# A change to a kernel

A Trainium2 kernel in raw Bass. Each change is traced through the code before it is run; then its result is given, and at the end why.

## The inputs

From the reference program:

~~~python
kernel_name = 'mk_gnn_preln_d4_gnn_r32_a97d9e'
~~~

The reference program's inputs, by name, type and shape:

~~~text
x: float32 [50000, 128]
src: int32 [50000]
dst: int32 [50000]
edge_attr_128: float32 [50000, 128]
edge_attr_32: float32 [50000, 32]
edge_type_8: int32 [50000]
L0_gnn_W1: float32 [256, 128]
L0_gnn_b1: float32 [128]
L0_gnn_W2: float32 [128, 128]
L0_gnn_b2: float32 [128]
L1_gnn_Wk: float32 [128, 128]
L1_gnn_bk: float32 [128]
L1_gnn_Wv: float32 [128, 128]
L1_gnn_bv: float32 [128]
L1_gnn_Wo: float32 [128, 128]
L1_gnn_bo: float32 [128]
L1_gnn_bn1_g: float32 [128]
L1_gnn_bn1_b: float32 [128]
L1_gnn_W1: float32 [256, 128]
L1_gnn_b1: float32 [256]
L1_gnn_W2: float32 [128, 256]
L1_gnn_b2: float32 [128]
L1_gnn_bn2_g: float32 [128]
L1_gnn_bn2_b: float32 [128]
L2_gnn_W_node: float32 [128, 128]
L2_gnn_W_center_node: float32 [128, 128]
L2_gnn_W_concat_node: float32 [256, 128]
L2_gnn_W_edge: float32 [32, 128]
L2_gnn_ln_weight: float32 [128]
L2_gnn_ln_bias: float32 [128]
L3_gnn_weight: float32 [8, 128, 128]
L3_gnn_bias: float32 [128]
~~~

## The kernel

This version passes the check below. Parts that the changes do not touch are left out, as marked.

~~~python
from contextlib import ExitStack
import numpy as np
import concourse.bass as bass
from concourse import mybir
ALU = mybir.AluOpType
ACT = mybir.ActivationFunctionType
F32 = mybir.dt.float32
BF16 = mybir.dt.bfloat16
I32 = mybir.dt.int32
SP = mybir.EngineType.SP
AX = mybir.AxisListType
ACT_ENGINE = mybir.EngineType.Activation
P = 128
D = 128
TILES = 4
# ... lines 16 to 21 left out
SLOPE = (1.0 / 8.0 + 1.0 / 3.0) / 2.0
FAR = float(1 << 22)
LOW = 1e30
HALVES = 2
HALF = ROWS // HALVES
RUN_COLS = D + 2
# ... lines 28 to 61 left out
def live(j, steps):
    return not isinstance(j, int) or 0 <= j < steps
def begun(j):
    return not isinstance(j, int) or j >= 0
def moved(j, u, dmas=1):
    return (j - u % SLOTS) * (16 * dmas // SLOTS) + 16 * dmas
def all_moved(steps, u, dmas=1):
    return len(range(u, steps, SLOTS)) * 16 * dmas
def at(slots, u):
    return slots[u % len(slots)]
# ... lines 72 to 94 left out
def starts_of(nc, k, i, col, n, engine=SP):
# ... lines 96 to 121 left out
    def made(self, name, shape, n=2, dt=F32):
        return self.slots(n, name, shape, dt), self.sem(name + "_ready")
# ... lines 124 to 130 left out
class Norm:
# ... lines 132 to 139 left out
    def moments_of(self, dve, x, i, u):
        for t in range(TILES):
            last = dve.bn_stats(at(self.stats, u)[:, t, :], x[:, t, :])
        last.then_inc(self.stats_done, 1)
        dve.wait_ge(self.stats_done, i + 1)
        if begun(i - 4):
            dve.wait_ge(self.shift_done, i - 3)
        dve.sem_inc(self.turn, 1)
        for t in range(TILES):
            last = dve.bn_aggr(at(self.moments, u)[:, t, :], at(self.stats, u)[:, t, :])
        last.then_inc(self.moments_done, 1)
# ... lines 151 to 170 left out
    def apply(self, act, out, x, func, i, u):
        act.wait_ge(self.shift_done, i + 1)
        for t in range(TILES):
            last = act.activation(out[:, t, :], x[:, t, :], func, bias=at(self.shift, u)[:, t:t + 1],
                                  scale=at(self.rstd, u)[:, t:t + 1])
        return last
class Kept:
    def __init__(self, nc, ctx, size):
        def tile(name, shape, dt=F32):
            return ctx.enter_context(nc.sbuf_tensor(name, shape, dt))
        self.ident = tile("ident", [D, D])
# ... lines 182 to 207 left out
        self.b2_rep = tile("b2_rep", [P, TILES, D])
# ... lines 209 to 242 left out
def prepare(nc, size, a, scratch, out, k):
    S = size.steps
    with Phase(nc, "prep") as ph:
# ... lines 246 to 316 left out
        def _(sp):
# ... lines 318 to 336 left out
            for tile, src in ((k.b2_rep, a["L0_b2"]), (k.ln_w_rep, a["L2_ln_w"]), (k.ln_b_rep, a["L2_ln_b"]),
# ... lines 338 to 368 left out
        def _(pool):
            pool.memset(k.zero[:, :], 0.0).then_inc(zero_ready, 1)
            pool.memset(k.ident[:, :], 0.0).then_inc(consts, 1)
            pool.wait_ge(consts, 1)
            pool.affine_select(out=k.ident[:, :], in_=k.ident[:, :], compare_op=ALU.not_equal, fill=1.0, base=0,
# ... lines 374 to 389 left out
        def _(pe):
            pe.wait_ge(consts, 11)
            pe.wait_ge(lasts_ready, 1)
            pe.transpose(ps_a[0:32, 1, 0:S], totals[:, 0, :], k.ident[0:S, 0:S])
            pe.transpose(ps_a[0:32, 2, 0:S], totals[:, 1, :], k.ident[0:S, 0:S]).then_inc(lasts_turned, 1)
            pe.wait_ge(fronts_ready, 1)
            pe.transpose(ps_b[0:S, 0, 0:32], carried[:, 0, 0:S], k.ident[0:32, 0:32])
            pe.transpose(ps_b[0:S, 1, 0:32], carried[:, 1, 0:S], k.ident[0:32, 0:32]).then_inc(fronts_turned, 1)
            pe.wait_ge(lists_ready, 1)
            for t in range(TILES):
                pe.transpose(ps_a[:, t, 0:S], inv_deg[:, t * P:(t + 1) * P], k.ident[0:S, 0:S])
                pe.transpose(ps_c[:, t, 0:S], first_at[:, t * P:(t + 1) * P], k.ident[0:S, 0:S])
                pe.transpose(ps_e[:, t, 0:S], place_last[:, t * P:(t + 1) * P], k.ident[0:S, 0:S])
                pe.transpose(ps_f[:, t, 0:S], run_slot[:, t * P:(t + 1) * P], k.ident[0:S, 0:S])
                last_one = pe.transpose(ps_g[:, t, 0:S], tail[:, t * P:(t + 1) * P], k.ident[0:S, 0:S])
# ... lines 405 to 412 left out
        def _(dve):
# ... lines 414 to 477 left out
            for h in range(HALVES):
                half = slice(h * HALF, (h + 1) * HALF)
                dve.tensor_scalar(run_slot[:, half], runs[:, half], runs[:, h * HALF:h * HALF + 1], 1.0, ALU.subtract,
                                  ALU.add)
                end = dve.tensor_scalar(tail[:, half], runs[:, half], runs[:, (h + 1) * HALF - 1:(h + 1) * HALF], None,
# ... lines 483 to 493 left out
            done(dve.tensor_tensor(w2_plus_one[:, :], w2[:, :], k.ident[:, :], ALU.add))
# ... lines 495 to 528 left out
def mean_edges(nc, size, a, scratch, k):
    S = size.steps
    with Phase(nc, "e0") as ph:
# ... lines 532 to 535 left out
        x, x_in = ph.loaded("x", [P, TILES, D])
# ... lines 537 to 540 left out
        pick, pick_ready = ph.made("pick", [P, HALVES, 3 * P])
# ... lines 542 to 547 left out
        norm = Norm(ph, "norm")
        ps_t = ph.banks("t")
        ps_c = [ph.ps(f"c{h}", (P, HALVES, RUN_COLS)) for h in range(HALVES)]
        ps_m, ps_r = ph.banks("m"), ph.banks("r")
        block = ph.ctx.enter_context(nc.Block())
        @block.sync
        def _(sp):
# ... lines 555 to 559 left out
            def body(i, u):
                if live(i, S):
                    if begun(i - 4):
                        sp.wait_ge(at(x_in, u), moved(i - 4, u, TILES))
# ... lines 564 to 589 left out
        def _(pool):
            def body(i, u):
                if live(i, S):
# ... lines 593 to 596 left out
                    gather(pool, at(x, u), a["x"], at(idx, u), 0, at(x_in, u))
            each_step(body, S, 0)
        @block.vector
        def _(dve):
            def body(i, u):
# ... lines 602 to 613 left out
                if live(j, S):
# ... lines 615 to 617 left out
                    for t in range(TILES):
                        wide = P * (1 + t % HALVES)
                        ins = dve.tensor_scalar(at(pick, u - 9)[:, t // HALVES, P * (t % HALVES):P * (t % HALVES) + wide],
# ... lines 621 to 631 left out
                if live(j, S):
                    norm.scale_of(dve, j, u - 1, h_ready)
                if live(i, S):
                    dve.wait_ge(at(x_in, u), moved(i, u, TILES))
                    norm.moments_of(dve, at(x, u), i, u)
            each_step(body, S, 9)
        @block.scalar
        def _(act):
            def body(i, u):
                j = i - 1
                if live(j, S):
                    norm.std_of(act, k, j, u - 1)
                j = i - 11
                if live(j, S):
                    act.wait_ge(pack_done, j + 1)
                    if begun(j - 6):
                        act.wait_ge(placed, (j - 5) * HALVES * 16)
                    for b in range(HALVES):
                        ins = act.activation(at(packed, u - 11)[:, HALVES * b:HALVES * b + HALVES, :], ps_c[b][:, :, :],
                                             ACT.Copy)
                    ins.then_inc(packed_ready, 1)
                j = i - 4
                if live(j, S):
                    act.wait_ge(turned, j + 1)
                    if begun(j - 2):
                        act.wait_ge(msg_done, j - 1)
                    act.activation(at(ht, u)[:, :, :], at(ps_t, u)[:, :, :], ACT.Copy).then_inc(ht_ready, 1)
                j = i - 6
                if live(j, S):
                    act.wait_ge(msg_done, j + 1)
                    if begun(j - 2):
                        act.wait_ge(run_ready, j - 1)
                    act.activation(at(msg, u - 6)[:, :], flat(at(ps_m, u - 6)), ACT.Identity, bias=k.b1[:, :]
                                   ).then_inc(msg_ready, 1)
                j = i - 2
                if live(j, S):
                    if begun(j - 2):
                        act.wait_ge(turned, j - 1)
                    norm.apply(act, at(h, u - 2), at(x, u - 2), ACT.Relu, j, u - 2).then_inc(h_ready, 1)
            each_step(body, S, 11)
        @block.tensor
        def _(pe):
            def body(i, u):
                j = i - 5
                if live(j, S):
                    pe.wait_ge(at(edge_in, u - 5), moved(j, u - 5))
                    if begun(j - 2):
                        pe.wait_ge(msg_ready, j - 1)
                    pe.matmul(flat(at(ps_m, u - 5)), k.w1_edge[:, :], at(edge, u - 5)[:, :], start=True, stop=False)
                    pe.wait_ge(ht_ready, j + 1)
                    pe.matmul(flat(at(ps_m, u - 5)), k.w1_node[:, :], flat(at(ht, u - 5)), start=False, stop=True
                              ).then_inc(msg_done, 1)
                j = i - 8
                if live(j, S):
                    pe.wait_ge(run_ready, j + 1)
                    if begun(j - 2):
                        pe.wait_ge(res_ready, j - 1)
                    for t in range(TILES):
                        ins = pe.transpose(at(ps_r, u - 8)[:, t, :], at(run, u - 8)[:, t * P:(t + 1) * P], k.ident[:, :])
                    ins.then_inc(out_done, 1)
                j = i - 3
                if live(j, S):
                    pe.wait_ge(h_ready, j + 1)
                    if begun(j - 2):
                        pe.wait_ge(ht_ready, j - 1)
                    for t in range(TILES):
                        ins = pe.transpose(at(ps_t, u - 3)[:, t, :], at(h, u - 3)[:, t, :], k.ident[:, :])
                    ins.then_inc(turned, 1)
                j = i - 10
                if live(j, S):
                    pe.wait_ge(res_ready, j + 1)
                    pe.wait_ge(pick_ready, j + 1)
                    if begun(j - 1):
                        pe.wait_ge(packed_ready, j)
                    for b in range(HALVES):
                        low, high = HALVES * b, HALVES * b + 1
                        pe.matmul(ps_c[b][:, 0, :], at(pick, u - 10)[:, b, 0:P], at(res, u - 10)[:, low, :], start=True,
                                  stop=False)
                        pe.matmul(ps_c[b][:, 0, :], at(pick, u - 10)[:, b, P:2 * P], at(res, u - 10)[:, high, :],
                                  start=False, stop=True)
                        ins = pe.matmul(ps_c[b][:, 1, :], at(pick, u - 10)[:, b, 2 * P:3 * P],
                                        at(res, u - 10)[:, high, :], start=True, stop=True)
                    ins.then_inc(pack_done, 1)
            each_step(body, S, 10)
def mean_nodes(nc, size, a, scratch, k):
    S = size.steps
    with Phase(nc, "n0") as ph:
        x, x_in = ph.loaded("x", [P, TILES, D])
        mean, mean_in = ph.loaded("mean", [P, TILES, RUN_COLS])
        local_ready = ph.sem("local_ready")
        pick, pick_ready = ph.made("pick", [P, TILES, P])
# ... lines 723 to 729 stand in the diff
        x1_out, h1_out = ph.dma_sems("x1_out"), ph.dma_sems("h1_out")
        kept_ready, mean_done, copy_turn = ph.sem("kept_ready"), ph.sem("mean_done"), ph.sem("copy_turn")
        pool_turn = ph.sem("pool_turn")
        norm = Norm(ph, "norm")
        ps_m = [[ph.ps(f"m{u}{b}", (P, HALVES, D + 1)) for b in range(HALVES)] for u in range(2)]
        ph.sems.append(k.filled)
        block = ph.ctx.enter_context(nc.Block())
        @block.sync
        def _(sp):
            def body(i, u):
                if live(i, S):
                    begins = starts_of(nc, k, i, HALVES, TILES)
                    if begun(i - 4):
                        sp.wait_ge(mean_done, i - 3)
                    for t in range(TILES):
                        sp.dma_start(at(mean, u)[:, t, :], scratch["mean_runs"][bass.ds(begins[t], P), :]
                                     ).then_inc(at(mean_in, u), 16)
                j = i - 1
                if live(j, S):
                    if begun(j - 4):
                        sp.wait_ge(x1_ready, j - 3)
                    sp.dma_start(flat(at(x, u - 1)), rows_of(a["x"], j)).then_inc(at(x_in, u - 1), 16)
            each_step(body, S, 1)
        @block.gpsimd
        def _(pool):
            def body(i, u):
                j = i - 5
                if live(j, S):
                    pool.wait_ge(first_edge_ready, j + 1)
                    pool.wait_ge(h1_ready, j + 1)
                    pool.sem_inc(pool_turn, 1)
                    scatter(pool, scratch["at_first"], at(h1, u - 5), at(first_edge, u - 5), size.rows - 1,
                            at(scattered, u - 5))
            pool.wait_ge(k.filled, 16)
            each_step(body, S, 5)
            for u in range(SLOTS):
                pool.wait_ge(scattered[u], all_moved(S, u, TILES))
        @block.tensor
        def _(pe):
            def body(i, u):
                j = i - 1
# ... lines 771 to 781 stand in the diff
        def _(dve):
            def body(i, u):
                j = i - 2
                if live(j, S):
                    dve.wait_ge(mean_done, j + 1)
                    for b in range(HALVES):
                        half = slice(HALVES * b, HALVES * b + HALVES)
# ... lines 789 to 801 stand in the diff
                        ins = dve.scalar_tensor_tensor(
# ... lines 803 to 823 stand in the diff
                    if begun(j - 4):
                        dve.wait_ge(at(scattered, u), moved(j - 4, u, TILES))
                    dve.sem_inc(copy_turn, 1)
                    dve.tensor_copy(at(first_edge, u)[:, :],
                                    k.first_edges[:, bass.ds(j, 1), :].rearrange("p a t -> p (a t)")
                                    ).then_inc(first_edge_ready, 1)
                if live(i, S):
                    dve.wait_ge(at(mean_in, u), moved(i, u, TILES))
                    if begun(i - 2):
                        dve.wait_ge(pick_ready, i - 1)
                    local = k.local[:, bass.ds(i, 1), :].rearrange("p a t -> p (a t)")
                    dve.tensor_tensor(local, at(mean, u)[:, :, D + 1],
                                      k.block_at[:, bass.ds(i, 1), :].rearrange("p a t -> p (a t)"), ALU.subtract
                                      ).then_inc(local_ready, 1)
                    dve.wait_ge(local_ready, i + 1)
                    if begun(i - 2):
                        dve.wait_ge(mean_done, i - 1)
                    dve.tensor_tensor(at(pick, u)[:, :, :],
                                      k.place_row[:, 0:P].unsqueeze(1).broadcast_to([P, TILES, P]),
                                      spread(local, P), ALU.is_equal).then_inc(pick_ready, 1)
# ... lines 844 to 853 stand in the diff
                    act.wait_ge(x1_ready, j + 1)
                    act.dma_start(rows_of(scratch["x1"], j), flat(at(x1, u - 3))).then_inc(at(x1_out, u - 3), 16)
                j = i - 4
                if live(j, S):
                    if begun(j - 4):
                        act.wait_ge(at(h1_out, u), moved(j - 4, u))
                    if begun(j - 4):
                        act.wait_ge(at(scattered, u), moved(j - 4, u, TILES))
                    norm.apply(act, at(h1, u), at(x1, u), ACT.Relu, j, u).then_inc(h1_ready, 1)
                j = i - 5
                if live(j, S):
                    act.wait_ge(h1_ready, j + 1)
                    act.dma_start(rows_of(scratch["h1"], j), flat(at(h1, u - 5))).then_inc(at(h1_out, u - 5), 16)
            each_step(body, S, 5)
            for u in range(SLOTS):
                act.wait_ge(x1_out[u], all_moved(S, u))
                act.wait_ge(h1_out[u], all_moved(S, u))
def attention_edges(nc, size, a, scratch, k):
    S = size.steps
    G = S // GROUP
    assert S % GROUP == 0
    GH = GROUP * HEADS
    with Phase(nc, "e1") as ph:
        idx, idx_in = ph.sb("idx", [P, S, 2 * TILES], I32), ph.sem("idx_in")
        half, half_in = ph.sb("half", [P, S, 2 * HALVES]), ph.sem("half_in")
        hs, hs_in = ph.loaded("hs", [P, TILES, D])
        hd, hd_in = ph.loaded("hd", [P, TILES, D])
        keep, keep_in = ph.loaded("keep", [P, ROWS], BF16)
        row, row_in = ph.loaded("row", [P, LISTS * TILES], I32)
        group_keep = ph.slots(2, "group_keep", [GH, ROWS + 1], BF16)
        group_keep_in, group_tail_in = ph.dma_sems("group_keep_in", 2), ph.dma_sems("group_tail_in", 2)
        hst, hst_ready = ph.made("hst", [D, ROWS], HELD)
        hdt, hdt_ready = ph.made("hdt", [D, ROWS], 3)
        kq, kq_ready = ph.made("kq", [D, ROWS])
        pv, pv_ready = ph.made("pv", [P, TILES, D])
        pick, pick_ready = ph.made("pick", [P, TILES, HALF])
        att, att_ready = ph.made("att", [D, ROWS])
        packed, packed_ready = ph.made("packed", [P, TILES, D], 6)
        placed = ph.sem("placed")
        zeroed = ph.sem("zeroed")
        pool_turn = ph.sem("pool_turn")
        hs_turned, hd_turned, k_done, score_done = (ph.sem(n) for n in ("hs_turned", "hd_turned", "k_done", "score_done"))
        v_done, pack_done, out_done, carry_done = (ph.sem(n) for n in ("v_done", "pack_done", "out_done", "carry_done"))
        head_win, consts_ready = ph.sb("head_win", [D, 2 * GH - HEADS]), ph.sem("consts_ready")
        minus_low, one = ph.sb("minus_low", [P, 1]), ph.sb("one", [1, 1])
        score, score_ready = ph.sb("score", [GH, ROWS]), ph.sem("score_ready")
        drop = ph.sb("drop", [GH, ROWS + 1])
        most, spare = ph.sb("most", [GH, ROWS]), ph.sb("spare", [GH, ROWS])
        back, top = ph.sb("back", [GH, ROWS]), ph.sb("top", [GH, ROWS])
        arg, ex, ex_ready = ph.sb("arg", [GH, ROWS]), ph.sb("ex", [GH, ROWS]), ph.sem("ex_ready")
        den, weight = ph.sb("den", [GH, ROWS]), ph.sb("weight", [GH, ROWS])
        through, behind = ph.sb("through", [GH, 1]), ph.sb("behind", [GH, 1])
        start_col = ph.sb("start_col", [GH, 1])
        front, front_drop, front_keep, front_state, back_drop, back_first, back_state, den_front, den_state = (
            ph.sb(n, [1, HEADS, GROUP + 1]) for n in ("front", "front_drop", "front_keep", "front_state", "back_drop",
                                                      "back_first", "back_state", "den_front", "den_state"))
        state_row = ph.sb("state_row", [1, GROUP, HEADS])
        last_top, last_den = ph.sb("last_top", [1, HEADS]), ph.sb("last_den", [1, HEADS])
        fall, fall_ready = ph.sb("fall", [1, HEADS]), ph.sem("fall_ready")
        decay, decay_ready = ph.sb("decay", [1, HEADS]), ph.sem("decay_ready")
        factor, factor_row = ph.sb("factor", [1, HEADS]), ph.sb("factor_row", [1, D])
        factor_col = ph.sb("factor_col", [D, 1])
        carry = ph.slots(3, "carry", [D, 1])
        weight_t, weight_t_ready = ph.made("weight_t", [P, TILES, GH])
        chain = ph.sem("chain")
        (most_done, front_done, back_done, back_state_done, arg_done, den_done, den_state_done, den_back_done,
         den_back_state_done, weight_done, factor_done) = (ph.sem(n) for n in (
             "most_done", "front_done", "back_done", "back_state_done", "arg_done", "den_done", "den_state_done",
             "den_back_done", "den_back_state_done", "weight_done", "factor_done"))
        (most_row, front_col, back_row, back_col, top_ends, den_row, den_col, den_back_row, den_back_col, weight_turned,
         factor_spread) = (ph.sem(n) for n in (
             "most_row", "front_col", "back_row", "back_col", "top_ends", "den_row", "den_col", "den_back_row",
             "den_back_col", "weight_turned", "factor_spread"))
        ps_hs, ps_hd, ps_k, ps_v, ps_p, ps_r = (ph.ps(n) for n in ("hs", "hd", "k", "v", "p", "r"))
        ps_s, ps_x = ph.ps("s", (P, ROWS)), ph.ps("x", (P, ROWS))
        row_at = [slice(n * GH, (n + 1) * GH) for n in range(3)]
        col_at, first_at, end_at, factor_at = GH * 4, GH * 4 + 1, GH * 4 + 1 + HEADS, GH * 4 + 1 + 2 * HEADS
        block = ph.ctx.enter_context(nc.Block())
        def by_head(rows):
            return rows.rearrange("a (t h) -> a h t", h=HEADS)
# ... lines 934 to 940 left out
        def _(sp):
            sp.dma_start(idx[:, :, :], scratch["idx"].rearrange("p (s c) -> p s c", s=S)).then_inc(idx_in, 16)
            sp.dma_start(half[:, :, :].rearrange("p s c -> p (s c)"),
# ... lines 944 to 962 left out
        def _(dve):
# ... lines 964 to 1061 left out
            def carry_step(j):
# ... lines 1063 to 1068 left out
                for h in range(HALVES):
                    own = flat(ps_p)[:, h * HALF:(h + 1) * HALF]
                    new = carry[(j * HALVES + h) % 3]
                    dve.scalar_tensor_tensor(new[:, :], held[0][:, :], half[:, j, HALVES + h:HALVES + h + 1],
                                             own[:, HALF - 1:HALF], ALU.mult, ALU.add)
                    done(dve.scalar_tensor_tensor(own[:, 0:1], held[0][:, :], half[:, j, h:h + 1], own[:, 0:1],
# ... lines 1075 to 1077 left out
            for n in range(STEPS):
# ... lines 1079 to 1122 left out
                if 0 <= j < S:
                    dve.wait_ge(at(row_in, j), moved(j, j))
                    for t in range(TILES):
                        dve.tensor_scalar(at(pick, j)[:, t, 0:HALF - 1], k.place_row[:, 0:HALF - 1],
                                          at(row, j)[:, RUN_SLOT * TILES + t:RUN_SLOT * TILES + t + 1].bitcast(F32), None,
                                          ALU.is_equal)
                    dve.tensor_copy(at(pick, j)[:, :, HALF - 1], values(at(row, j), TAIL)).then_inc(pick_ready, 1)
        @block.scalar
        def _(act):
# ... lines 1132 to 1141 left out
            for n in range(STEPS):
                j = n - 1
                if 0 <= j < S:
# ... lines 1145 to 1147 left out
                    act.activation(at(hst, j)[:, :], flat(ps_hs), ACT.Copy).then_inc(hst_ready, 1)
                g = group_of(n, 0)
                if g is not None:
# ... lines 1151 to 1155 left out
                    act.activation(score[:, :], ps_s[0:GH, :], ACT.Copy)
                    act.activation(drop[:, :], group_keep[g % 2][:, :], ACT.Identity, bias=minus_low[0:GH, :], scale=LOW
                                   ).then_inc(score_ready, 1)
                g = group_of(n, 11)
                if g is not None:
# ... lines 1161 to 1163 left out
                    act.activation(at(weight_t, g)[:, :, :].rearrange("p t c -> p (t c)"), ps_x[:, 0:TILES * GH], ACT.Copy
                                   ).then_inc(weight_t_ready, 1)
                j = n - 34
                if 0 <= j < S:
# ... lines 1168 to 1170 left out
                    act.activation(at(packed, j)[:, :, :], ps_r[:, :, :], ACT.Copy).then_inc(packed_ready, 1)
# ... lines 1172 to 1207 left out
        def _(pe):
            pe.wait_ge(consts_ready, 3)
            def to_row(at_cols, col, ready=None):
                ins = pe.matmul(ps_x[0:1, at_cols], col, k.ident[0:GH, 0:GH], start=True, stop=True)
# ... lines 1212 to 1215 left out
            def ends(tile, ready):
                pe.matmul(ps_x[0:1, first_at:first_at + HEADS], tile[:, 0:1], k.ident[0:GH, 0:HEADS], start=True, stop=True)
                pe.matmul(ps_x[0:1, end_at:end_at + HEADS], tile[:, ROWS - 1:ROWS], k.ident[0:GH, GH - HEADS:GH],
# ... lines 1219 to 1221 left out
            for n in range(STEPS):
# ... lines 1223 to 1231 left out
                if i < S:
# ... lines 1233 to 1235 left out
                    for t in range(TILES):
                        ins = pe.transpose(ps_hs[:, t, :], at(hs, i)[:, t, :], k.ident[:, :])
# ... lines 1238 to 1244 left out
                if i < S:
# ... lines 1246 to 1248 left out
                    for t in range(TILES):
                        ins = pe.transpose(ps_hd[:, t, :], at(hd, i)[:, t, :], k.ident[:, :])
# ... lines 1251 to 1268 left out
                if 0 <= j < S:
# ... lines 1270 to 1273 left out
                    for t in range(TILES):
                        h = t // HALVES
                        ins = pe.matmul(flat(ps_p)[:, h * HALF:(h + 1) * HALF], at(pv, j)[:, t, :], at(pick, j)[:, t, :],
# ... lines 1277 to 1319 left out
                if g is not None:
                    pe.wait_ge(weight_done, g + 1)
                    for t in range(TILES):
                        pe.matmul(ps_x[:, t * GH:(t + 1) * GH], weight[:, t * P:(t + 1) * P], k.ident[0:GH, 0:GH],
# ... lines 1324 to 1335 left out
def attention_nodes(nc, size, scratch, k, held):
    S = size.steps
    with Phase(nc, "n1") as ph:
# ... lines 1339 to 1341 left out
        pick, pick_ready = ph.made("pick", [P, TILES, P], 4)
# ... lines 1343 to 1363 left out
        def _(dve):
            def body(i, u):
                if live(i, S):
                    if begun(i - 4):
                        dve.wait_ge(spread_done, i - 3)
                    dve.tensor_tensor(at(pick, u)[:, :, :],
# ... lines 1370 to 1390 left out
        def _(pe):
            def body(i, u):
                if live(i, S):
# ... lines 1394 to 1396 left out
                    for t in range(TILES):
                        ins = pe.transpose(at(ps_h, u)[:, t, :], at(h1, u)[:, t, :], k.ident[:, :])
# ... lines 1399 to 1404 left out
                    for t in range(TILES):
                        ins = pe.matmul(at(ps_t, u)[:, t, :], at(runs, u)[:, t, :], at(pick, u)[:, t, :], start=True,
# ... lines 1407 to 1434 left out
class BatchNorm:
    def __init__(self, ph, size, stats, gamma_beta, scale, shift):
# ... lines 1437 to 1439 left out
        self.gamma_beta, self.scale, self.shift = gamma_beta, scale, shift
    def vector(self, dve):
        dve.bn_aggr(self.mv[:, :], self.stats).then_inc(self.step, 1)
        dve.wait_ge(self.std_done, 1)
        dve.reciprocal(self.scale[:, :], self.std[:, :]).then_inc(self.step, 1)
        dve.wait_ge(self.step, 2)
        dve.tensor_tensor(self.scale[:, :], self.scale[:, :], self.gamma_beta[:, 0:1], ALU.mult
                          ).then_inc(self.step, 1)
        dve.wait_ge(self.step, 3)
        dve.tensor_tensor(self.shift[:, :], self.mv[:, 0:1], self.scale[:, :], ALU.mult).then_inc(self.step, 1)
# ... lines 1450 to 1456 left out
def feed_forward(nc, size, a, scratch, k, held):
    S = size.steps
    with Phase(nc, "ff") as ph:
# ... lines 1460 to 1483 left out
        ps_m = [ph.banks(f"m{n}") for n in range(2)]
# ... lines 1485 to 1508 left out
        def _(act):
            bn.scalar(act, k)
            def body(i, u):
                if live(i, S):
# ... lines 1513 to 1518 left out
                    act.activation(flat(at(hb, u)), flat(home(tt, held, i)), ACT.Identity, bias=k.bn1_shift[:, :],
                                   scale=k.bn1_scale[:, :]).then_inc(hb_ready, 1)
                j = i - 1
                if live(j, S):
# ... lines 1523 to 1525 left out
                    for n in range(2):
                        ins = act.activation(at(mid, u - 1)[:, n, :], flat(at(ps_m[n], u - 1)), ACT.Relu,
# ... lines 1528 to 1531 left out
        def _(pe):
            def body(i, u):
                if live(i, S):
# ... lines 1535 to 1537 left out
                    for n in range(2):
                        ins = pe.matmul(flat(at(ps_m[n], u)), k.ff1[:, n, :], flat(at(hb, u)), start=True, stop=True)
# ... lines 1540 to 1549 left out
                if i == SUMS_AT:
                    pe.wait_ge(sums_ready, 1)
                    pe.transpose(ps_a[0:32, 0, 0:S], totals[:, 0, :], k.ident[0:S, 0:S]).then_inc(sums_turned, 1)
                if i == SUMS_AT + 2:
                    pe.wait_ge(fronts_ready, 1)
                    pe.transpose(ps_b[0:S, 0, 0:32], carried[:, 0, 0:S], k.ident[0:32, 0:32]).then_inc(fronts_turned, 1)
                if i == BACKS_AT:
                    pe.wait_ge(ends_ready, 1)
                    pe.transpose(ps_a[0:32, 1, 0:S], totals[:, 1, :], k.ident[0:S, 0:S])
                    pe.transpose(ps_a[0:32, 2, 0:S], totals[:, 2, :], k.ident[0:S, 0:S]).then_inc(ends_turned, 1)
                if i == BACKS_AT + 3:
                    pe.wait_ge(backs_ready, 1)
                    pe.transpose(ps_b[0:S, 1, 0:32], carried[:, 1, 0:S], k.ident[0:32, 0:32])
                    pe.transpose(ps_b[0:S, 2, 0:32], carried[:, 2, 1:S + 1], k.ident[0:32, 0:32]).then_inc(backs_turned, 1)
                if i == TURN_AT:
                    pe.wait_ge(inv_ready, 1)
                    for t in range(TILES):
                        ins = pe.transpose(ps_a[:, t, 0:S], inv_rel[:, t * P:(t + 1) * P], k.ident[0:S, 0:S])
# ... lines 1568 to 1673 left out
def second_norm_nodes(nc, size, scratch, k, held):
    S = size.steps
    with Phase(nc, "n3") as ph:
        ut, ut_in = ph.loaded("ut", [D, ROWS])
        x1, x1_in = ph.loaded("x1", [P, TILES, D])
# ... lines 1679 to 1688 left out
        norm = Norm(ph, "norm")
# ... lines 1690 to 1693 left out
        def _(sp):
            def body(i, u):
                if live(i, S):
# ... lines 1697 to 1701 left out
                    sp.dma_start(flat(at(x1, u)), rows_of(scratch["x1"], i)).then_inc(at(x1_in, u), 16)
# ... lines 1703 to 1724 left out
        def _(act):
            bn.scalar(act, k)
            def body(i, u):
                if live(i, S):
# ... lines 1729 to 1731 left out
                    act.activation(at(vt, u)[:, :], at(ut, u)[:, :], ACT.Identity, bias=k.bn2_shift[:, :],
                                   scale=k.bn2_scale[:, :]).then_inc(vt_ready, 1)
                j = i - 3
                if live(j, S):
# ... lines 1736 to 1738 left out
                    act.activation(at(h2t, u - 3)[:, :, :], at(ps_h, u - 3)[:, :, :], ACT.Copy).then_inc(h2t_ready, 1)
                j = i - 2
                if live(j, S):
# ... lines 1742 to 1748 left out
                    norm.apply(act, at(h2, u - 2), home(x2, held, j), ACT.Relu, j, u - 2).then_inc(h2_ready, 1)
                j = i - 1
                if live(j, S):
                    norm.std_of(act, k, j, u - 1)
# ... lines 1753 to 1757 left out
        def _(pe):
            def body(i, u):
                if live(i, S):
# ... lines 1761 to 1763 left out
                    for t in range(TILES):
                        ins = pe.transpose(at(ps_v, u)[:, t, :], at(vt, u)[:, t * P:(t + 1) * P], k.ident[:, :])
# ... lines 1766 to 1776 left out
                if live(j, S):
# ... lines 1778 to 1780 left out
                    for t in range(TILES):
                        ins = pe.transpose(at(ps_h, u)[:, t, :], at(h2, u - 2)[:, t, :], k.ident[:, :])
# ... lines 1783 to 1785 left out
        def _(dve):
            bn.vector(dve)
            def body(i, u):
                if live(i - 2, S):
                    norm.scale_of(dve, i - 2, u - 2, h2_ready)
                j = i - 1
                if live(j, S):
# ... lines 1793 to 1798 left out
                    dve.tensor_tensor(home(x2, held, j)[:, :, :], at(ps_v, u - 1)[:, :, :], at(x1, u - 1)[:, :, :],
# ... lines 1800 to 1806 left out
                    norm.moments_of(dve, home(x2, held, j), j, u - 1)
# ... lines 1808 to 1814 left out
def gated_edges(nc, size, a, scratch, k):
    S = size.steps
    with Phase(nc, "e2") as ph:
# ... lines 1818 to 1885 left out
        def _(dve):
            def body(i, u):
                j = i - 1
                if live(j, S):
# ... lines 1890 to 1899 left out
                    for t in range(TILES):
                        half = slice(t // 2 * HALF, (t // 2 + 1) * HALF)
                        ins = dve.tensor_tensor_reduce(spare[t][:, :], at(same, u - 1)[:, t, :], k.place_row[:, half],
# ... lines 1903 to 1924 left out
                if live(i, S):
# ... lines 1926 to 1931 left out
                    for t in range(TILES):
                        half = slice(t // 2 * HALF, (t // 2 + 1) * HALF)
                        ins = dve.tensor_scalar(at(same, u)[:, t, :], at(keys, u)[:, half], at(mine, u)[:, t:t + 1],
# ... lines 1935 to 1949 left out
        def _(act):
            def body(i, u):
                if live(i, S):
# ... lines 1953 to 1955 left out
                    act.activation(at(gate, u)[:, :, :], ps_g[:, :, :], ACT.Copy).then_inc(gate_ready, 1)
                j = i - 3
                if live(j, S):
# ... lines 1959 to 1962 left out
                    act.activation(at(res, u - 3)[:, :, :], at(ps_r, u - 3)[:, :, :], ACT.Copy).then_inc(res_ready, 1)
                j = i - 2
                if live(j, S):
# ... lines 1966 to 1968 left out
                    act.activation(at(sums, u)[:, :, :], at(ps_s, u)[:, :, :], ACT.Copy).then_inc(sums_ready, 1)
            run_steps(act, body, S, 3)
        @block.tensor
        def _(pe):
            def body(i, u):
# ... lines 1974 to 1981 left out
                if live(i, S):
# ... lines 1983 to 1985 left out
                    for t in range(TILES):
                        ins = pe.transpose(ps_t[:, t, :], at(hd, u)[:, t, :], k.ident[:, :])
# ... lines 1988 to 2005 left out
                if live(j, S):
# ... lines 2007 to 2010 left out
                    for t in range(TILES):
                        half = slice(t // 2 * HALF, (t // 2 + 1) * HALF)
                        ins = pe.matmul(flat(at(ps_s, u))[:, half], at(msg, u)[:, t, :], at(same, u - 2)[:, t, :],
# ... lines 2014 to 2016 left out
def gated_nodes(nc, size, scratch, k, held):
    S = size.steps
    with Phase(nc, "n4") as ph:
# ... lines 2020 to 2027 left out
        norm = Norm(ph, "norm")
# ... lines 2029 to 2047 left out
        def _(pe):
            def body(i, u):
                if live(i, S):
# ... lines 2051 to 2053 left out
                    pe.matmul(flat(at(ps_z, u)), k.ident[:, :], flat(at(low, u)), start=True, stop=False)
                    pe.wait_ge(at(high_in, u), moved(i, u))
                    pe.matmul(flat(at(ps_z, u)), k.ident[:, :], flat(at(high, u)), start=False, stop=True
# ... lines 2057 to 2059 left out
        def _(dve):
            def body(i, u):
# ... lines 2062 to 2068 left out
                if live(i, S):
                    dve.wait_ge(z_done, i + 1)
                    norm.moments_of(dve, at(ps_z, u), i, u)
# ... lines 2072 to 2080 left out
                if live(j, S):
                    norm.scale_of(dve, j, u - 1, zn_ready)
            each_step(body, S, 3)
        @block.scalar
        def _(act):
            def body(i, u):
                j = i - 1
                if live(j, S):
                    norm.std_of(act, k, j, u - 1)
                j = i - 2
                if live(j, S):
                    if begun(j - 3):
                        act.wait_ge(zw_ready, j - 2)
                    norm.apply(act, at(zn, j), at(ps_z, u - 2), ACT.Identity, j, u - 2).then_inc(zn_ready, 1)
# ... lines 2095 to 2101 left out
def relation_edges(nc, size, a, scratch, k):
    S = size.steps
    with Phase(nc, "e3") as ph:
# ... lines 2105 to 2119 left out
        norm = Norm(ph, "norm")
        ps_t, ps_y, ps_k = ph.ps("t"), ph.ps("y"), ph.ps("k")
        ps_m, ps_r = ph.banks("m"), ph.banks("r")
# ... lines 2123 to 2157 left out
        def _(dve):
            def body(i, u):
# ... lines 2160 to 2181 left out
                if live(j, S):
                    norm.scale_of(dve, j, u - 1, part_ready,
                                  k.inv_rel[:, bass.ds(j, 1), :].rearrange("p a t -> p (a t)"))
                if live(i, S):
# ... lines 2186 to 2191 left out
                    norm.moments_of(dve, at(xb, u), i, u)
            run_steps(dve, body, S, 8, 12)
        @block.scalar
        def _(act):
            def body(i, u):
                j = i - 1
                if live(j, S):
                    norm.std_of(act, k, j, u - 1)
                j = i - 4
                if live(j, S):
# ... lines 2202 to 2204 left out
                    act.activation(at(part_t, u)[:, :], flat(ps_t), ACT.Copy).then_inc(part_t_ready, 1)
                j = i - 7
                if live(j, S):
# ... lines 2208 to 2210 left out
                    act.activation(at(msg, u - 7)[:, :], flat(at(ps_m, u - 7)), ACT.Copy).then_inc(msg_ready, 1)
                j = i - 10
                if live(j, S):
# ... lines 2214 to 2216 left out
                    act.activation(at(res, u - 10)[:, :, :], at(ps_r, u - 10)[:, :, :], ACT.Copy).then_inc(res_ready, 1)
                j = i - 2
                if live(j, S):
                    if begun(j - 2):
                        act.wait_ge(turned, j - 1)
                    norm.apply(act, at(part, u - 2), at(xb, u - 2), ACT.Relu, j, u - 2).then_inc(part_ready, 1)
            run_steps(act, body, S, 10, 16)
        @block.tensor
        def _(pe):
            def body(i, u):
                j = i - 9
                if live(j, S):
# ... lines 2229 to 2231 left out
                    for t in range(TILES):
                        ins = pe.transpose(at(ps_r, u - 9)[:, t, :], at(run, u - 9)[:, t * P:(t + 1) * P],
                                           k.ident[:, :])
                    ins.then_inc(out_done, 1)
                j = i - 3
                if live(j, S):
# ... lines 2238 to 2240 left out
                    for t in range(TILES):
                        ins = pe.transpose(ps_t[:, t, :], at(part, u - 3)[:, t, :], k.ident[:, :])
                    ins.then_inc(turned, 1)
                j = i - 6
                if live(j, S):
# ... lines 2246 to 2248 left out
                    for r in range(RELS):
                        ins = pe.matmul(flat(at(ps_m, u - 6)), k.rel_w[:, r, :], at(by_rel, u - 6)[:, r, :],
# ... lines 2251 to 2268 left out
    S = size.steps
# ... lines 2270 to 2320 left out
def kernel(**inputs):
# ... lines 2322 to 2326 left out
    S, R = size.steps, size.rows
# ... lines 2328 to 2331 left out
    before = np.concatenate([np.full(1, -1, i32), dst[:-1]])
# ... lines 2333 to 2365 left out
    scratch = {n: table(n, (R, D)) for n in ("x1", "h1", "at_first", "x2", "x3")}
# ... lines 2367 to 2383 left out
~~~

## The check

Each version is built for the chip and then run in the instruction-level simulator with its race detector on. The run must end, and the outputs must be finite and agree with the reference within bounds. A version can fail by a data race, a semaphore race, a deadlock, NaN or inf, wrong values, a read of memory that it has not written, or a refusal by the build. The simulator fills memory that was never written with NaN and refuses most reads of bytes that still belong to an earlier tile.

## Change 1, to the kernel above

~~~diff
--- before.py
+++ after.py
@@ -723,7 +723,7 @@
         absent, absent_ready = ph.made("absent", [P, TILES])
         first_edge, first_edge_ready = ph.made("first_edge", [P, TILES], 4, I32)
         scattered = ph.dma_sems("scattered")
-        biased, biased_ready = ph.made("biased", [P, TILES, D])
+        scaled, scaled_ready = ph.made("scaled", [P, TILES, D])
         leaky, leaky_ready = ph.made("leaky", [P, TILES, D])
         x1, x1_ready = ph.made("x1", [P, TILES, D], 4)
         h1, h1_ready = ph.made("h1", [P, TILES, D], 4)
@@ -771,11 +771,13 @@
                 if live(j, S):
                     pe.wait_ge(pick_ready, j + 1)
                     if begun(j - 2):
-                        pe.wait_ge(biased_ready, j - 1)
+                        pe.wait_ge(leaky_ready, j - 1)
                         pe.wait_ge(kept_ready, j - 1)
                     for t in range(TILES):
-                        ins = pe.matmul(at(ps_m, u - 1)[t // HALVES][:, t % HALVES, :], at(pick, u - 1)[:, t, :],
-                                        at(mean, u - 1)[:, t, 0:D + 1], start=True, stop=True)
+                        pe.matmul(at(ps_m, u - 1)[t // HALVES][:, t % HALVES, :], at(pick, u - 1)[:, t, :],
+                                  at(mean, u - 1)[:, t, 0:D + 1], start=True, stop=False)
+                        ins = pe.matmul(at(ps_m, u - 1)[t // HALVES][:, t % HALVES, 0:D], k.ident[:, :],
+                                        k.b2_rep[:, t, :], start=False, stop=True)
                     ins.then_inc(mean_done, 1)
             each_step(body, S, 1)
         @block.vector
@@ -789,13 +791,6 @@
                         ins = dve.tensor_scalar(at(absent, u)[:, half], at(ps_m, u)[b][:, :, D], 0.5, FAR, ALU.is_lt,
                                                 ALU.mult)
                     ins.then_inc(absent_ready, 1)
-                    if begun(j - 2):
-                        dve.wait_ge(leaky_ready, j - 1)
-                    for b in range(HALVES):
-                        half = slice(HALVES * b, HALVES * b + HALVES)
-                        ins = dve.tensor_tensor(at(biased, u)[:, half, :], at(ps_m, u)[b][:, :, 0:D],
-                                                k.b2_rep[:, half, :], ALU.add)
-                    ins.then_inc(biased_ready, 1)
                     dve.wait_ge(absent_ready, j + 1)
                     for b in range(HALVES):
                         half = slice(HALVES * b, HALVES * b + HALVES)
@@ -803,21 +798,6 @@
                             k.first_edges[:, bass.ds(j, 1), half].rearrange("p a t -> p (a t)"), at(ps_m, u)[b][:, :, D],
                             -1.0, at(absent, u)[:, half], ALU.add, ALU.add)
                     ins.then_inc(kept_ready, 1)
-                    dve.wait_ge(biased_ready, j + 1)
-                    if begun(j - 2):
-                        dve.wait_ge(x1_ready, j - 1)
-                    dve.scalar_tensor_tensor(at(leaky, u)[:, :, :], at(biased, u)[:, :, :], SLOPE,
-                                             at(biased, u)[:, :, :], ALU.mult, ALU.max).then_inc(leaky_ready, 1)
-                    dve.wait_ge(leaky_ready, j + 1)
-                    dve.wait_ge(at(x_in, u - 2), moved(j, u - 2))
-                    if begun(j - 4):
-                        dve.wait_ge(at(x1_out, u - 2), moved(j - 4, u - 2))
-                    if begun(j - 4):
-                        dve.wait_ge(h1_ready, j - 3)
-                    dve.tensor_tensor(at(x1, u - 2)[:, :, :], at(leaky, u)[:, :, :], at(x, u - 2)[:, :, :], ALU.add
-                                      ).then_inc(x1_ready, 1)
-                    dve.wait_ge(x1_ready, j + 1)
-                    norm.moments_of(dve, at(x1, u - 2), j, u - 2)
                 j = i - 4
                 if live(j, S):
                     dve.wait_ge(kept_ready, j + 1)
@@ -844,10 +824,39 @@
                 j = i - 3
                 if live(j, S):
                     norm.scale_of(dve, j, u - 3, h1_ready)
+                j = i - 2
+                if live(j, S):
+                    dve.wait_ge(scaled_ready, j + 1)
+                    if begun(j - 2):
+                        dve.wait_ge(x1_ready, j - 1)
+                    for b in range(HALVES):
+                        half = slice(HALVES * b, HALVES * b + HALVES)
+                        ins = dve.tensor_tensor(at(leaky, u)[:, half, :], at(ps_m, u)[b][:, :, 0:D],
+                                                at(scaled, u)[:, half, :], ALU.max)
+                    ins.then_inc(leaky_ready, 1)
+                    dve.wait_ge(leaky_ready, j + 1)
+                    dve.wait_ge(at(x_in, u - 2), moved(j, u - 2))
+                    if begun(j - 4):
+                        dve.wait_ge(at(x1_out, u - 2), moved(j - 4, u - 2))
+                    if begun(j - 4):
+                        dve.wait_ge(h1_ready, j - 3)
+                    dve.tensor_tensor(at(x1, u - 2)[:, :, :], at(leaky, u)[:, :, :], at(x, u - 2)[:, :, :], ALU.add
+                                      ).then_inc(x1_ready, 1)
+                    dve.wait_ge(x1_ready, j + 1)
+                    norm.moments_of(dve, at(x1, u - 2), j, u - 2)
             each_step(body, S, 4)
         @block.scalar
         def _(act):
             def body(i, u):
+                j = i - 2
+                if live(j, S):
+                    act.wait_ge(kept_ready, j + 1)
+                    if begun(j - 2):
+                        act.wait_ge(leaky_ready, j - 1)
+                    for b in range(HALVES):
+                        half = slice(HALVES * b, HALVES * b + HALVES)
+                        ins = act.activation(at(scaled, u)[:, half, :], at(ps_m, u)[b][:, :, 0:D], ACT.Copy, scale=SLOPE)
+                    ins.then_inc(scaled_ready, 1)
                 j = i - 3
                 if live(j, S):
                     norm.std_of(act, k, j, u - 3)
~~~

### Trace

1. Hunks in order.
 - Declarations: `biased` becomes `scaled`, 2 slots of `[P, TILES, D]` F32, semaphore `scaled_ready`.
 - PE: the wait on `biased_ready` becomes `leaky_ready`. The one matmul per t over D+1 columns becomes a pair: the old one with `stop=False`, then `k.ident` times `k.b2_rep[:, t, :]` into columns 0:D with `start=False, stop=True`.
 - DVE, first part: the `biased` add goes.
 - DVE, second part: leaky, the x1 add and `moments_of` go from this place.
 - DVE, end of body: leaky (now a max of `ps_m` and `scaled`), the x1 add and `moments_of` return after `scale_of`.
 - ACT: at the head of the body, `ps_m` columns 0:D times SLOPE go to `scaled`.

2. Arithmetic. `k.ident.T @ b2_rep[:, t, :]` is `b2_rep[:, t, :]`, so columns 0:D hold spread mean plus b2, the old `biased`. SLOPE is (0.125+0.3333)/2 = 0.229, between 0 and 1, so max(y, 0.229y) is the old leaky. Column D is untouched by the second matmul and still holds the value that `absent` and the kept edges read. The values agree.

3. Does the first-matmul flag wipe a partial sum? `ps_m[u][b]` is 2·129·4 = 1032 bytes. Two such would be 2064, over a 2048-byte bank, so two cannot share one bank whole. For b=0: t=0 starts and clears the bank's bits, writing columns 0..128; its partner adds on 0..127, whose bits are set. Then t=1 starts, clears the bits again and writes columns 129..257; its partner adds on 129..256. By the Trainium skill's PSUM page only bits are cleared, not data, and nothing adds to t=0 after t=1 begins. The groups are consecutive, never both open. t=2,3 repeat this on b=1.

4. Column D takes part in a `start=True, stop=False` matmul and is never covered by a `stop=True`. Is it unfinished when DVE reads it? The PSUM page says `last_mm` has no observable effect, and that a synchronised read of a partial sum is allowed. DVE reads after `mean_done`, carried by the last matmul of t=3, and matmuls complete in program order per the TensorE page. Column D's bit is set and its value final. A stricter build check on the flag is not shown; it remains a small doubt.

5. Operands. The new matmul has a stationary `[128,128]` F32 and a moving `[128,128]` F32, both in SBUF, output 128 columns in PSUM. `ident` is written by Pool in `prep`; `b2_rep` is loaded by `sp` in `prep`. The removed DVE line read `b2_rep` in this phase with no wait of its own, so its ordering was placed before the phase; the lines ending `prep` are left out. PE reads it under the same phase entry. `act.activation(..., ACT.Copy, scale=SLOPE)` reads PSUM and writes SBUF with an immediate scale, which ACTIVATE takes. The new DVE max has one PSUM and one SBUF tensor input, within the limit of one from PSUM.

6. Slots. DVE uses `at(scaled, u)`, `at(leaky, u)` and `at(ps_m, u)` for j=i-2; ACT uses `at(scaled, u)` and `at(ps_m, u)` for the same j. PE writes `at(ps_m, u - 1)` for j=i-1. Step 3: PE at i=4, u=4 writes slot 3 mod 2 = 1; ACT and DVE at i=5, u=5 read slot 1. They match.

7. PSUM bank sharing, step j=6. PE writes after `leaky_ready` ≥ 5 and `kept_ready` ≥ 5, so step 4's leaky and kept are over. ACT's read of step 4 precedes them: leaky(4) waited for `scaled_ready` ≥ 5. Next DVE reads column D after `mean_done` ≥ 7. ACT reads after `kept_ready` ≥ 7, whose increment is on the last DVE reader; absent finished earlier by `absent_ready`. Between kept(6) and leaky(6), DVE runs first_edge, local, pick and `scale_of`; the printed ones touch no PSUM. Then leaky(6) waits for `scaled_ready` ≥ 7, on ACT's second half. ACT, DVE and PE take each bank in turn. Meanwhile PE may write step 7 only in the other slot, whose banks are different by step 3's size unless `ph.ps` packs tensors across banks, which a matmul output could not tolerate.

8. SBUF reuse. `scaled(6)` overwrites `scaled(4)`: ACT waits for `leaky_ready` ≥ 5, leaky(4) being its only reader. `leaky(6)` overwrites leaky(4): the wait `x1_ready` ≥ 5 covers x1(4). `absent(6)` overwrites absent(4), read by kept(4): `mean_done` ≥ 7 follows PE's retained `kept_ready` ≥ 5. x1 keeps its waits on `x1_out` and `h1_ready`. The matmul pair's last instruction carries `mean_done`, so `mean` and `pick` are freed only after both have been read.

9. First trips. i=0, DVE: pick(0). i=1, PE: matmuls(0), `mean_done`=1. i=2, DVE: kept(0), then pick(2) waits for `mean_done` ≥ 1, met; then leaky(0) waits for `scaled_ready` ≥ 1. ACT at i=2 has only scaled(0), with `kept_ready` ≥ 1 already given. So x1(0) and moments(0) follow. i=3: DVE kept(1) needs `mean_done` ≥ 2, from PE at i=2, with no leaky wait as j-2 < 0. ACT does scaled(1), then std(0); DVE `scale_of(0)` waits for that std. Is this a cycle? scaled(1) needs kept(1) only, which DVE has already issued, so no.

10. Middle trip i=10. PE: matmuls(9) need `pick_ready` ≥ 10 (DVE body 9) and `leaky_ready` ≥ 8, leaky(7), end of DVE body 9. DVE body 10: kept(8) needs matmuls(8), PE body 9, which needs leaky(6), DVE body 8. pick(10) needs `mean_done` ≥ 9, the same. `scale_of(7)` needs ACT std(7), after scaled(8), which needs kept(8) and `leaky_ready` ≥ 7, leaky(6). leaky(8) needs scaled(8). ACT apply(6) needs shift(6), DVE body 9. All point backwards or to lines DVE has already passed.

11. Last trip: scaled(S-1) at i=S+1, inside ACT's `each_step(body, S, 5)` and DVE's lag 4. SP's x(S-1) comes at i=S, in lag 1. The counts end equal.

12. `moments_of` now follows `scale_of` of the previous step. moments(8) waits for `shift_done` ≥ 5, shift(4), issued in DVE body 7. The order scale(i-1), moments(i) is served by counts, not by place, so it stands. `stats_done` and `turn` still rise once per step on DVE alone; `scaled_ready` has one incrementer, ACT, and `leaky_ready` one, DVE. A wait cannot be met by another source.

13. Space: `scaled` replaces `biased` at the same size. No printed line still names `biased`.

14. Weighing: no fault was found. The riskiest access is ACT's read of `ps_m`, between two DVE reads of the same bank. It is closed by `act.wait_ge(kept_ready, j + 1)` before it and `dve.wait_ge(scaled_ready, j + 1)` after it. The remaining doubt is column D's missing stop flag. The forecast is a pass.

Verdict before the run: it passes the check (chance of passing: 85 in 100).

### Result

The version passed the check.

## Why change 1 passed

A near version failed with a data race:

~~~text
PsumBankConflict: PSUM bank conflict (core 0): Activation READ(n0_m00) and the earlier DVE READ(n0_m00) both use PSUM bank 0, partitions 0-31, and nothing orders them: the earlier instruction is DVE instruction #1777 and engine Activation is only synchronized with DVE instructions through #1774.
Prior Instruction I-17527 : DVE TensorScalarPtr wait:S[n0_mean_done]>=1 out=[dt.float32@n0_absent0_set:[[4, 128], [1, 2]]] in=[dt.float32@n0_m00_set+128:[[258, 128], [129, 2]], 0.5, 4194304] op0=AluOpType.is_lt reverse0=False op1=AluOpType.mult reverse1=False apply_transpose=False is_tensor_scalar_addr=False is_scalar_tensor_tensor=False is_tensor_tensor_scan=False negate_second_output=False 
[cut]
~~~

From that version to this one (the hunks that bear on the fault; 2 others are left out):

~~~diff
--- before.py
+++ after.py
@@ -849,5 +851,5 @@
                 j = i - 2
                 if live(j, S):
-                    act.wait_ge(mean_done, j + 1)
+                    act.wait_ge(kept_ready, j + 1)
                     if begun(j - 2):
                         act.wait_ge(leaky_ready, j - 1)
~~~

The easiest place to break is PSUM tile `ps_m`: ACT now reads columns 0:D, while DVE reads column D of the same tile for `absent` and `kept`, and `mean_done` alone does not order the two engines' reads. ACT waits with `act.wait_ge(kept_ready, j + 1)`. That increment sits on the last `kept` instruction, which comes after `dve.wait_ge(absent_ready, j + 1)`, so both column-D readers are finished. DVE's next read, the `ALU.max`, waits with `dve.wait_ge(scaled_ready, j + 1)`, and PE's refill waits for `leaky_ready` and `kept_ready`.

The near version waited on `mean_done` in ACT. Its message names an Activation read of `n0_m00` against instruction I-17527, the `absent` read from `n0_m00_set+128`, which waits `n0_mean_done>=1`: bank 0, partitions 0-31, unordered. Different columns do not help. The rule comes from the message and from the Trainium skill's PSUM page, which says two engines' reads of one bank and quadrant collide, disjoint columns included. The printed hunk is the ordering that was missing. The two other hunks are left out; whether the wait alone would pass was not run, but in the printed code it is this wait that orders these reads.

On a chip. No chip run of this version is shown, and a pass in the simulator leaves that open.

The trace in hindsight. The forecast was right. Steps 7 and 14 decided it, naming the two waits around ACT's read. One false phrase is in step 7: after "step 4's leaky and kept are over" it says "ACT's read of step 4 precedes them". ACT's read precedes leaky(4) but follows kept(4), since ACT waits `kept_ready` ≥ 5; step 7 says the right order for step 6 a few lines on. Step 4's "Column D's bit is set" is also false for t=0 and t=2: as step 3 says, the start of the next group in the bank clears those bits. The data stays, so step 4's conclusion holds.

Step 5's ordering of `b2_rep` and step 12's counts inside `Norm` rest partly on left-out lines, and step 7's bank separation is a guess about `ph.ps`. The pass settles, for the simulator, the doubt about column D without `stop=True` in step 4, and these three.

To carry over. When a change adds a second engine reading a PSUM tile, check that its wait covers every other engine's earlier read of the same bank and quadrant, even in other columns, and not just the matmul that filled it, and that the other engines' next accesses there are ordered after its read.
